# A change to a kernel

A Trainium2 kernel in raw Bass. Each change is traced through the code before it is run; then its result is given, and at the end why.

## The inputs

From the reference program:

~~~python
kernel_name = 'mk_gnn_preln_d1_gnn_r8_6732b0'
~~~

The reference program's inputs, by name, type and shape:

~~~text
x: float32 [12500, 256]
src: int32 [212500]
dst: int32 [212500]
edge_attr_128: float32 [212500, 128]
node_vec1: float32 [12500, 1]
node_vec1_n2: float32 [12500, 1]
L0_gnn_z_in: float32 [512, 256]
L0_gnn_z_out: float32 [512, 256]
L0_gnn_W_cent: float32 [1, 256]
L0_gnn_b_cent: float32 [256]
L0_gnn_W_vor: float32 [1, 256]
L0_gnn_b_vor: float32 [256]
L0_gnn_W_sum: float32 [128, 256]
L0_gnn_b_sum: float32 [256]
~~~

## The kernel

This version passes the check below. Parts that the changes do not touch are left out, as marked.

~~~python
from contextlib import ExitStack
import concourse.bass as bass
from concourse import mybir
ALU = mybir.AluOpType
AXIS = mybir.AxisListType
ACT = mybir.ActivationFunctionType
F32 = mybir.dt.float32
BF16 = mybir.dt.bfloat16
F16 = mybir.dt.float16
I32 = mybir.dt.int32
P = 128
TABLES = 0
QUAD = 4
LOAD_TILES = 5
EDGE_SLOTS = 6
NODE_P = 125
WIDE_P = 112
STORE_WINDOWS = 5
X_WINDOWS = 5
HEAD = 100
EPS = 1e-5
SEGMENT_QUADS = (25, 185, 130, 76)
ROW_GROUPS = (2, 2, 2, 2)
SORT_WINDOWS = 100
PIECE_SLOTS = 12
HOT_SLOTS = 9
PIECE_AHEAD = 3
PIECE_LAG = 5
PIECE_END = 6
ROWS_LOADED = 4
GROUPS_LOADED = 8
FOLD_LAG = (4, 6, 6, 2)
BANK_PIECES = (3, 3, 3, 1)
GATHERS = 15
GUEST_GATHERS = 18
GUEST_LEAD = 12
INDEX_RING = 8
HOT_RING = 5
COUNT_RING = 4
LOAD_AHEAD = 4
ROW_SLOTS = 55
REST_STORE = 6
REST_LOAD = 10
MARK = 2.0 ** 18
COUNT_LAG = 3
TURN_LAG = 4
PRODUCT_LAG = 5
ADD_LAG = 7
Z_LAG = 9
BACK = 28
BACK_LAG = 25
COUNTED = 2
BUDGET = 5.3
BACKLOG = 2.0
BASE = (0.7, 1.2, 2.5)
COST = {"keys": (8.0, 0.0, 0.0), "totals": (0.33, 0.35, 0.0), "starts": (2.0, 0.0, 0.0), "lists": (8.0, 2.0, 0.0),
        "hist": (0.7, 1.0, 0.0), "stats": (0.62, 0.0, 0.0), "degrees": (2.0, 0.0, 0.0), "indegrees": (0.3, 0.0, 0.0),
        "clear": (0.0, 0.0, 2.5), "node": (2.3, 0.0, 1.3), "piece2": (0.75, 0.66, 0.0)}
def gnn_kernel(nc, x, src, dst, edge, cent, vor, z_in, z_out, w_cent, b_cent, w_vor, b_vor, w_sum, b_sum,
               tables, out):
    N, D = x.shape
    E, F = edge.shape
    DEG = z_in.shape[0]
    KZ = DEG // P
    FULL = E // P
    REST = E - FULL * P
    NT = FULL + (REST > 0)
    NQ = -(-NT // QUAD)
    NW = N // NODE_P
    SW = SORT_WINDOWS
    LOC = NODE_P
    ROW, SUM, KEY = F + 2, F + 1, F + 1
    NTP = NQ * QUAD
    NLOAD = FULL // LOAD_TILES
    assert N == NW * NODE_P and NODE_P <= P and NW <= P and F == P and NW == SW
    assert NT % QUAD == 1 and REST > 0 and FULL % LOAD_TILES == 0 and DEG % P == 0
    assert NW % X_WINDOWS == 0 and DEG <= 2048 and sum(SEGMENT_QUADS) == NQ and SW * QUAD <= 512
    NS = len(SEGMENT_QUADS)
    CLEARS = 5
    GUESTS = NW - ROW_SLOTS
    assert GUESTS <= ROW_SLOTS and GUESTS % X_WINDOWS == 0 and ROW_SLOTS % X_WINDOWS == 0 and X_WINDOWS == STORE_WINDOWS
    batches = ((0, GUESTS), (GUESTS, NW))
    REST_PARTS = GUESTS // X_WINDOWS
    X_ORDER = list(range(ROW_SLOTS // X_WINDOWS, NW // X_WINDOWS)) + list(range(REST_PARTS, ROW_SLOTS // X_WINDOWS)) + list(
        range(REST_PARTS))
    order = [i * X_WINDOWS + w for i in X_ORDER for w in range(X_WINDOWS)]
    x_quad = [SEGMENT_QUADS[0] + 4 + 2 * j if i >= REST_PARTS else NQ for j, i in enumerate(X_ORDER)]
    out_quad = [0] * REST_PARTS
    quad0 = [sum(SEGMENT_QUADS[:s]) for s in range(NS + 1)]
    def segment_of(q):
        return max(s for s in range(NS) if quad0[s] <= q)
    edges_in = [(quad0[s + 1] - quad0[s]) * QUAD * P if s + 1 < NS else E - quad0[s] * QUAD * P for s in range(NS)]
    assert max(edges_in) + P < MARK and all(q * QUAD % LOAD_TILES == 0 for q in quad0[:NS])
    rows_in = [P * g for g in ROW_GROUPS]
    GMAX = max(ROW_GROUPS)
    pieces = [edges_in[s] // rows_in[s] + SW for s in range(NS)]
    piece0 = [sum(pieces[:s]) for s in range(NS + 1)]
    CMAX = max(pieces)
    assert CMAX <= 512
    area = [nc.dram_tensor(f"sorted{s}", (edges_in[s] + rows_in[s], ROW), F32).ap() for s in range(NS)]
    def tiles(q):
        return range(min(QUAD, NT - q * QUAD))
    def scattered(slot, n):
        return sum(1 for c in range(min(n, FULL)) if c // LOAD_TILES % EDGE_SLOTS == slot)
    key_chunks = [(0, 0, HEAD), (0, HEAD, NTP // 2), (0, NTP // 2, NT), (1, 0, NTP // 2), (1, NTP // 2, NT)]
    KEYS = len(key_chunks)
    SRC_KEYS = 3
    assert HEAD >= SEGMENT_QUADS[0] * QUAD
    side = [[] for _ in range(NQ)]
    todo = {"totals": [(segment_of(h), ("totals", h, 0)) for h in range(quad0[1], NQ)],
            "piece": [(s, ("piece", s, c)) for s in range(NS - 1) for c in range(pieces[s])],
            "hist": [(0, ("hist", n, 0)) for n in range(NQ)] + [(0, ("indegrees", 0, 0))],
            "node": [x for b, (j0, j1) in enumerate(batches) for x in [(0, ("degrees", b, 0))]
                     + [(0, ("node", j, (j > j0) + 2 * (j < j1))) for j in range(j0, j1 + 1)]],
            "stats": [(0, ("stats", j, 0)) for j in range(NW)]}
    KEYS1 = quad0[1] + KEYS - SRC_KEYS
    STATS0 = quad0[1] + 40
    backlog = [0.0, 0.0, 0.0]
    def cost(item):
        return COST[f"piece{ROW_GROUPS[item[1]]}" if item[0] == "piece" else item[0]]
    def put(q, item):
        side[q].append(item)
        for e in range(3):
            backlog[e] += cost(item)[e]
# ... lines 125 to 129 left out
    for i in range(SRC_KEYS, KEYS):
        put(quad0[1] + i - SRC_KEYS, ("keys", i, 0))
    for s in range(1, NS):
        put(quad0[s] - 4, ("starts", s, 0))
        put(quad0[s] + PIECE_LAG + 1, ("lists", s, 0))
    backlog = [0.0, 0.0, 0.0]
    for q in range(2, NQ):
        s = segment_of(q)
        for e in range(3):
            backlog[e] = max(0.0, backlog[e] + BASE[e] - BUDGET)
        left = [x for x in todo["totals"] if x[0] == s + 1]
        if left and q >= quad0[s] + (6 if s == 0 else 10):
            for _ in range(min(-(-len(left) // max(1, quad0[s + 1] - 4 - q)), len(left))):
                put(q, todo["totals"].pop(0)[1])
        ready = max((o for o in range(NS - 1) if q >= quad0[o + 1] + PIECE_LAG), default=-1)
        left = [x for x in todo["piece"] if x[0] <= ready]
        if left:
            end = quad0[ready + 2] + PIECE_LAG if ready + 2 < NS else NQ + PIECE_END
            for _ in range(min(-(-len(left) // max(1, end - q)), len(left))):
                put(q, todo["piece"].pop(0)[1])
        for _ in range(2):
            j = NW - len(todo["stats"])
            if j < NW and q >= (STATS0 if j < GUESTS else max(x_quad[j // X_WINDOWS], STATS0) + 12):
                put(q, todo["stats"].pop(0)[1])
        for line in ("hist", "node"):
            while q >= KEYS1 and todo[line]:
                kind, b, part = todo[line][0][1]
                if kind == "degrees" and NW - len(todo["stats"]) < (GUESTS, NW)[b]:
                    break
                if max(backlog[e] + min(COST[kind][e], BUDGET) for e in range(3)) > BUDGET + BACKLOG:
                    break
                put(q, todo[line].pop(0)[1])
                if kind == "node" and part % 2 and b % X_WINDOWS == 0 and b <= GUESTS:
                    out_quad[b // X_WINDOWS - 1] = q + REST_STORE
                    x_quad[X_ORDER.index(b // X_WINDOWS - 1)] = q + REST_LOAD
# ... lines 165 to 167 left out
    after = [x[1] for kind in ("piece", "hist", "node") for x in todo[kind]]
    side_ahead = [side[q] for q in range(PIECE_AHEAD, NQ)]
    side_ahead = [sum(side[0:PIECE_AHEAD + 1], [])] + side_ahead[1:] + [after] + [[] for _ in range(PIECE_AHEAD - 1)]
    assert len(side_ahead) == NQ
    ahead = pieces[NS - 1] - SW
    tail_adds = sorted([(4 + w * (ahead + 20) // ROW_SLOTS if w < ROW_SLOTS
                         else ahead + BACK_LAG + (w - ROW_SLOTS) * (NW - BACK_LAG - 5) // GUESTS, "z_in", w) for w in range(NW)]
                       + [(ahead + ADD_LAG + w, "product", w) for w in range(NW)]
                       + [(ahead + Z_LAG + w, "z_out", w) for w in range(NW)])
# ... lines 177 to 179 left out
    step_of = {(kind, w): at for at, kind, w in tail_adds}
    lead = {g: step_of[g] - ahead if n < GUEST_GATHERS else GUEST_LEAD for n, g in enumerate(guests)}
    z_order = sorted(guests + others, key=lambda g: (step_of[g] - lead.get(g, 0), g[0] == "z_out"))
    ring_of = {g: (ring, n, order_) for ring, order_ in enumerate((others, guests)) for n, g in enumerate(order_)}
    store_start = list(range(0, SW - STORE_WINDOWS + 1, STORE_WINDOWS)) + [SW - 2, SW]
    with ExitStack() as ctx:
        def sb(name, shape, dt=F32):
            return ctx.enter_context(nc.sbuf_tensor(name, shape, dt))
        def sem(name):
            return ctx.enter_context(nc.semaphore(name))
# ... lines 190 to 205 left out
        normed = gate_normed[:, 4 * D:6 * D].rearrange("p (b n) -> p b n", b=2)
        hot_w = sb("hot_w", [P, HOT_RING, 2, SW, 2], BF16)
        hot_t = sb("hot_t", [P, COUNT_RING, 2, SW, 2], BF16)
        z_places = ([z_rows[:, i, :] for i in range(GATHERS)],
                    [area_[:, i * D:(i + 1) * D] for area_ in (dst_parts[:, :, :].rearrange("p k t -> p (k t)").bitcast(F32),
                                                               key_f, gate_normed) for i in range(GUEST_GATHERS // 3)])
        ident = sb("ident", [P, P])
        before_b = sb("before_b", [P, P], BF16)
        after_b = sb("after_b", [P, P], BF16)
        unmark_b = sb("unmark_b", [P, P], BF16)
        ones_b = sb("ones_b", [P, P], BF16)
        ones_f = sb("ones_f", [P, 1])
        mark_col = sb("mark_col", [P, 1])
# ... lines 219 to 222 left out
        iota_c = sb("iota_c", [P, CMAX], F16)
        junk = sb("junk", [P, QUAD, SW], BF16)
        pos_f = sb("pos_f", [P, 4, QUAD])
        pos_i = sb("pos_i", [P, INDEX_RING, QUAD], I32)
        counts = sb("counts", [P, max(SW * QUAD, CMAX)])
        upto = sb("upto", [P, max(SW * QUAD, CMAX)])
        start_of = sb("start_of", [P, 2, SW * QUAD])
        lists = sb("lists", [P, 5, SW])
        n_int = sb("n_int", [P, 2, SW], I32)
        cols = sb("cols", [P, 2])
        row_f = counts[:, 0:CMAX]
        step = upto[:, 0:CMAX]
        row_i = sb("row_i", [P, CMAX], I32)
        wkey = sb("wkey", [P, 2, CMAX])
        piece_ring = sb("piece_ring", [P, PIECE_SLOTS, GMAX, ROW])
        hot_n = sb("hot_n", [P, HOT_SLOTS, GMAX, LOC])
        sumT = hot_t[:, :, :, :, :].rearrange("p b g w t -> p (b g w t)").bitcast(F32)[:, 0:2 * LOC].rearrange("p (b n) -> p b n", b=2)
        vec_cols = sb("vec_cols", [P, 2, NW])
        rows_b = sb("rows_b", [P, 5, D])
        w_sb = sb("w_sb", [P, D])
        stats = sb("stats", [P, 2, 6])
        meanvar = sb("meanvar", [P, NW, 2])
        rstd = sb("rstd", [P, 3, NW])
        shift = sb("shift", [P, NW])
        deg_i = sb("deg_i", [P, NW], I32)
        out_i = sb("out_i", [P, NW], I32)
        fill = piece_ring[:, 0, :, :].rearrange("p k f -> p (k f)")
        iota_n = piece_ring[:, 1, :, :].rearrange("p k f -> p (k f)")[:, 0:P]
        bank = [ctx.enter_context(nc.psum_tensor(f"bank{i}", [P, 512], F32)) for i in range(8)]
        ps_rank = bank[0][:, 0:SW * QUAD]
        ps_total = bank[1]
        ps_piece = [[bank[2], bank[3]] if s == 0 else [bank[2], bank[3], bank[5]] for s in range(NS)]
        iota_ps = bank[4][:, 0:LOC]
        iota_pair = bank[4][:, P:P + LOC].bitcast(BF16).rearrange("p (n t) -> p n t", t=2)
        ps_in_count = bank[5][0:LOC, 0:NW]
        ps_sumT = bank[0:2]
        ps_y = bank[6:8]
        ps_gate = bank[7][0:NODE_P, 0:2 * D]
        s_src_in = sem("s_src_in")
        s_dst_in = sem("s_dst_in")
        s_const_in = sem("s_const_in")
        s_fill_out = sem("s_fill_out")
        s_edge = [sem(f"s_edge{i}") for i in range(EDGE_SLOTS)]
        s_edge_last = sem("s_edge_last")
        s_x = [sem(f"s_x{i}") for i in range(NW // X_WINDOWS)]
        s_scatter = [sem(f"s_scatter{i}") for i in range(EDGE_SLOTS)]
        s_scatter_last = sem("s_scatter_last")
        s_piece_in = [sem(f"s_piece_in{i}") for i in range(PIECE_SLOTS)]
        s_z_row = ([sem(f"s_z_row{i}") for i in range(GATHERS)], [sem(f"s_z_guest{i}") for i in range(GUEST_GATHERS)])
        s_out = [sem(f"s_out{i}") for i in range(REST_PARTS)]
        s_out_late = sem("s_out_late")
        s_guest = [sem(f"s_guest{i}") for i in range(REST_PARTS)]
        s_made = sem("s_made")
        s_cleared = sem("s_cleared")
        s_acc_clear = sem("s_acc_clear")
        s_keys = sem("s_keys")
        s_chain = sem("s_chain")
        s_hot_t = sem("s_hot_t")
        s_snap = sem("s_snap")
        s_sumT = sem("s_sumT")
        s_sumT_sb = sem("s_sumT_sb")
        s_total = sem("s_total")
        s_starts = sem("s_starts")
        s_list_row = sem("s_list_row")
        s_list_col = sem("s_list_col")
        s_step = sem("s_step")
        s_first_row = sem("s_first_row")
        s_first_taken = sem("s_first_taken")
        s_window_of = sem("s_window_of")
        s_lists = sem("s_lists")
        s_hot_w = sem("s_hot_w")
        s_rank = sem("s_rank")
        s_pos = sem("s_pos")
        s_based = sem("s_based")
        s_index = sem("s_index")
        s_row_key = sem("s_row_key")
        s_hot_n = sem("s_hot_n")
        s_piece = sem("s_piece")
        s_summed = sem("s_summed")
        s_hot = sem("s_hot")
        s_count = sem("s_count")
        s_mean = sem("s_mean")
        s_var = sem("s_var")
        s_root = sem("s_root")
        s_deg = sem("s_deg")
        s_in_deg = sem("s_in_deg")
        s_out_deg = sem("s_out_deg")
        s_pre = sem("s_pre")
        s_norm = sem("s_norm")
        s_gate = sem("s_gate")
        s_node = sem("s_node")
        s_y = sem("s_y")
        s_bias = sem("s_bias")
        s_y_bank = sem("s_y_bank")
        s_added = sem("s_added")
        def piece_sums(s, c):
            many = BANK_PIECES[s]
            place = c % many
            return ps_piece[s][c // many % len(ps_piece[s])][0:LOC, place * SUM:(place + 1) * SUM]
        def pieces_of_bank(s, c):
            many = BANK_PIECES[s]
            return min((c // many + 1) * many, pieces[s])
        def by_partition(ap):
            return ap.rearrange("(p w) d -> p w d", w=NW)
        def wait_scattered(eng, n):
            for slot in range(EDGE_SLOTS):
                if scattered(slot, n):
                    eng.wait_ge(s_scatter[slot], 16 * scattered(slot, n))
            if n > FULL:
                eng.wait_ge(s_scatter_last, 16)
        def loaded(engine, ap, top):
            return nc.values_load_multi_w_load_instructions(
                ap, engines=[engine], min_val=0, max_val=top,
                skip_runtime_bounds_check_because="the lists hold numbers that are clamped to this range when they are made")[1]
        class Rows:
            def __init__(self, eng, engine, s):
                self.eng, self.engine, self.s, self.values = eng, engine, s, []
            def load(self, c):
                eng, s = self.eng, self.s
                n = piece0[s] + c
                if c == 0:
                    eng.wait_ge(s_fill_out, 16 * NS)
                    wait_scattered(eng, min(quad0[s + 1] * QUAD, NT))
                    eng.wait_ge(s_lists, s + 1)
                if c % ROWS_LOADED == 0:
# ... lines 348 to 357 left out
        def _(sp):
            sp.dma_start(src_i[:, 0:FULL], src[0:FULL * P].rearrange("(p t) -> p t", p=P)).then_inc(s_src_in, 16)
            def load_edges(g):
                if g >= EDGE_SLOTS:
                    sp.wait_ge(s_scatter[g % EDGE_SLOTS], 16 * LOAD_TILES * (g // EDGE_SLOTS))
                sp.dma_start(edge_ring[:, g % EDGE_SLOTS, :, 0:F],
                             edge[0:FULL * P, :].rearrange("(p t) f -> p t f", p=P)[
                                 :, g * LOAD_TILES:(g + 1) * LOAD_TILES, :]).then_inc(s_edge[g % EDGE_SLOTS], 16)
# ... lines 366 to 376 left out
            for k, v in enumerate((w_cent, w_vor, b_cent, b_vor, b_sum)):
                row = v if k < 2 else v.rearrange("(o d) -> o d", o=1)
                sp.dma_start(rows_b[:, k, :], row[0].partition_broadcast(P)).then_inc(s_const_in, 16)
            sp.dma_start(w_sb[:, :], w_sum).then_inc(s_const_in, 16)
            def x_windows(j):
                i = X_ORDER[j]
                w0, w1 = i * X_WINDOWS, (i + 1) * X_WINDOWS
                at = w0 % ROW_SLOTS
                if i < REST_PARTS:
                    sp.wait_ge(s_guest[i], 32)
                for p0, p1 in ((0, WIDE_P), (WIDE_P, NODE_P)):
                    sp.dma_start(base[p0:p1, at:at + X_WINDOWS, :], by_partition(x)[p0:p1, w0:w1, :]).then_inc(s_x[j], 16)
            def guests_out(i):
                w0 = ROW_SLOTS + i * X_WINDOWS
                sp.wait_ge(s_node, (i + 1) * X_WINDOWS)
                for p0, p1 in ((0, WIDE_P), (WIDE_P, NODE_P)):
                    sp.dma_start(by_partition(out)[p0:p1, w0:w0 + X_WINDOWS, :],
                                 base[p0:p1, i * X_WINDOWS:(i + 1) * X_WINDOWS, :]).then_inc(s_guest[i], 16)
            def guests_in(i):
                w0 = ROW_SLOTS + i * X_WINDOWS
                sp.wait_ge(s_out[i], 32)
                for p0, p1 in ((0, WIDE_P), (WIDE_P, NODE_P)):
                    sp.dma_start(base[p0:p1, i * X_WINDOWS:(i + 1) * X_WINDOWS, :],
                                 by_partition(out)[p0:p1, w0:w0 + X_WINDOWS, :]).then_inc(s_guest[i], 16)
            rows = [Rows(sp, mybir.EngineType.SP, s) for s in range(NS)]
            for q in range(NQ):
                for g in range(EDGE_SLOTS, NLOAD):
                    if -(-(g - EDGE_SLOTS + 1) * LOAD_TILES // QUAD) + LOAD_AHEAD == q:
                        load_edges(g)
                if q == x_quad[0]:
# ... lines 407 to 425 left out
        def _(pool):
            g = nc.gpsimd
            g.iota(pid[:, :], pattern=[[0, 1]], base=0, channel_multiplier=1,
                   allow_small_or_imprecise_dtypes=True).then_inc(s_made, 1)
            g.iota(iota_n[:, :], pattern=[[1, P]], base=0, channel_multiplier=0,
                   allow_small_or_imprecise_dtypes=True).then_inc(s_made, 1)
            g.iota(iota_h[:, :, :], pattern=[[1, LOC], [0, 2]], base=0, channel_multiplier=0,
                   allow_small_or_imprecise_dtypes=True).then_inc(s_made, 1)
            g.iota(iota_c[:, :], pattern=[[1, CMAX]], base=0, channel_multiplier=0,
                   allow_small_or_imprecise_dtypes=True).then_inc(s_made, 1)
            for q in range(NQ):
                pool.wait_ge(s_index, q + 1)
                for t in tiles(q):
                    c = q * QUAD + t
                    index = pos_i[:, q % INDEX_RING, t:t + 1]
                    rows = area[segment_of(q)][:, :]
                    if c < FULL:
# ... lines 443 to 445 left out
                        g.indirect_dma_start(rows, bass.IndirectOffsetOnAxis(index, 0), edge_ring[:, slot, at, :],
                                             None).then_inc(s_scatter[slot], 16)
                    else:
                        pool.wait_ge(s_row_key, NLOAD + 1)
                        g.indirect_dma_start(rows, bass.IndirectOffsetOnAxis(index[0:REST, :], 0),
# ... lines 451 to 466 left out
        def _(dve):
            v = nc.vector
            chained = [0]
            def mark(ins):
                chained[0] += 1
                ins.then_inc(s_chain, 1)
                return chained[0]
            def need(count):
                dve.wait_ge(s_chain, count)
            def link(ins):
                need(mark(ins))
# ... lines 478 to 486 left out
            v.memset(zero_col[:, :], 0.0)
            v.memset(ones_b[:, :], 1.0).then_inc(s_cleared, 1)
            link(v.memset(ones_f[:, :], 1.0))
            dve.wait_ge(s_made, 2)
            v.tensor_scalar(ident[:, :], iota_n[:, 0:P], pid[:, :], None, ALU.is_equal)
            v.tensor_scalar(unmark_b[:, :], iota_n[:, 0:P], pid[:, :], -MARK, ALU.is_equal, ALU.mult)
            v.tensor_scalar(after_b[:, :], iota_n[:, 0:P], pid[:, :], None, ALU.is_le)
            link(v.tensor_scalar(junk[:, :, :].rearrange("p t n -> p (t n)")[:, 0:P], iota_n[:, 0:P], pid[:, :], MARK,
                                 ALU.is_equal, ALU.mult))
            v.scalar_tensor_tensor(out=before_b[:, :], in0=iota_n[:, 0:P], scalar=pid[:, :],
                                   in1=junk[:, :, :].rearrange("p t n -> p (t n)")[:, 0:P],
                                   op0=ALU.is_gt, op1=ALU.add)
            v.tensor_copy(iota_ps, iota_n[:, 0:LOC])
            dve.wait_ge(s_made, 3)
            link(v.tensor_copy(bank[4][:, P:P + LOC], iota_h[:, :, :].rearrange("p n t -> p (n t)").bitcast(F32)))
            link(v.tensor_scalar(valid[:, 0:1], pid[:, :], float(REST), None, ALU.is_lt))
            link(v.tensor_scalar(valid[:, 1:2], valid[:, 0:1], -1.0, None, ALU.add))
            def keys(i):
                k, c0, c1 = key_chunks[i]
                whole = (src_i, dst_i)[k][:, c0:c1]
                quot, rest, over = (work[:, (2 + j) * NTP + c0:(2 + j) * NTP + c1] for j in range(3))
                work_i = work[:, 5 * NTP + c0:5 * NTP + c1].bitcast(I32)
                dve.wait_ge((s_src_in, s_dst_in)[k], 32)
                link(v.tensor_scalar(rest, whole, -(NW - 1) / 2, 1.0 / NW, ALU.add, ALU.mult))
                link(v.tensor_copy(work_i, rest))
                link(v.tensor_copy(quot, work_i))
                link(v.scalar_tensor_tensor(out=rest, in0=quot, scalar=-float(NW), in1=whole, op0=ALU.mult, op1=ALU.add))
                link(v.tensor_scalar(over, rest, float(NW), None, ALU.is_ge))
                link(v.tensor_tensor(quot, quot, over, ALU.add))
                link(v.scalar_tensor_tensor(out=rest, in0=over, scalar=-float(NW), in1=rest, op0=ALU.mult, op1=ALU.add))
                if k == 0:
                    v.scalar_tensor_tensor(out=key_f[:, c0:c1], in0=rest, scalar=256.0, in1=quot,
                                           op0=ALU.mult, op1=ALU.add)
                full = min(c1, FULL) - c0
                to = (src_w[:, :], dst_parts[:, 1, :])[k]
                if k == 1:
                    v.tensor_copy(dst_parts[:, 0, c0:c1], quot)
                if c1 > FULL:
                    v.tensor_scalar(to[:, FULL:NT], rest[:, full:full + 1], valid[:, 0:1], valid[:, 1:2],
                                    ALU.mult, ALU.add)
                v.tensor_copy(to[:, c0:c0 + full], rest[:, 0:full]).then_inc(s_keys, 1)
                dve.wait_ge(s_keys, i + 1)
            def hot_tiles(to, keys_, h, n):
                part = keys_[:, h * QUAD:(h + 1) * QUAD].rearrange("p (g t) -> p g t", g=2)
                return v.tensor_tensor(to, part.unsqueeze(2).to_broadcast([P, 2, n, 2]),
                                       iota_pair[:, 0:n, :].unsqueeze(1).to_broadcast([P, 2, n, 2]), ALU.is_equal)
            def totals(h):
                if h >= COUNT_RING:
                    dve.wait_ge(s_total, h - COUNT_RING + 1)
                hot_tiles(hot_t[:, h % COUNT_RING, :, :, :], src_w, h, SW).then_inc(s_hot_t, 1)
            def by_window(ap):
                return ap.rearrange("p (g w t) -> p w g t", g=2, t=2)
            def starts(s):
                dve.wait_ge(s_total, quad0[s + 1])
                if s >= 2:
                    dve.wait_ge(s_rank, quad0[s - 1] + 1)
                many = counts[:, 0:SW * QUAD]
                v.tensor_copy(many.rearrange("p (w g t) -> p w g t", g=2, t=2),
                              by_window(ps_total[:, 0:SW * QUAD])).then_inc(s_snap, 1)
                dve.wait_ge(s_snap, s + 1)
                link(v.tensor_tensor_scan(upto[:, 0:SW * QUAD], ones_f[:, 0:1].to_broadcast([P, SW * QUAD]),
                                           many, 0.0, ALU.mult, ALU.add))
                v.tensor_tensor(start_of[:, s % 2, :], upto[:, 0:SW * QUAD], many, ALU.subtract).then_inc(s_starts, 1)
                dve.wait_ge(s_starts, s + 1)
            def make_lists(s):
                b = s % 2
                C = pieces[s]
                first = start_of[:, b, :].rearrange("p (w t) -> p w t", t=QUAD)[:, :, 0]
                many, ends, begins, origin, change = (lists[:, i, :] for i in range(5))
                v.tensor_scalar(n_int[:, 0, SW - 1:SW], first[:, SW - 1:SW], -1.0, edges_in[s] + rows_in[s] - 1.0,
                                ALU.mult, ALU.add)
                link(v.scalar_tensor_tensor(out=n_int[:, 0, 0:SW - 1], in0=first[:, 1:SW], scalar=rows_in[s] - 1.0,
                                            in1=first[:, 0:SW - 1], op0=ALU.add, op1=ALU.subtract))
                link(v.tensor_scalar(n_int[:, 1, :], n_int[:, 0, :], -rows_in[s], None, ALU.bitwise_and))
                link(v.tensor_scalar(many, n_int[:, 1, :], 1.0 / rows_in[s], 1.0, ALU.mult, ALU.max))
                link(v.tensor_tensor_scan(ends, ones_f[:, 0:1].to_broadcast([P, SW]), many, 0.0, ALU.mult, ALU.add))
                link(v.tensor_tensor(begins, ends, many, ALU.subtract))
                link(v.scalar_tensor_tensor(out=origin, in0=begins, scalar=-float(rows_in[s]), in1=first,
                                            op0=ALU.mult, op1=ALU.add))
                v.tensor_copy(change[:, 0:1], origin[:, 0:1])
                v.tensor_tensor(change[:, 1:SW], origin[:, 1:SW], origin[:, 0:SW - 1], ALU.subtract).then_inc(s_list_row, 1)
                dve.wait_ge(s_list_col, s + 1)
# ... lines 569 to 581 left out
            def piece(s, c):
                n = piece0[s] + c
                if c == 0:
                    dve.wait_ge(s_lists, s + 1)
                dve.wait_ge(s_piece_in[n % PIECE_SLOTS], 16 * (n // PIECE_SLOTS + 1))
                if n >= HOT_SLOTS:
                    dve.wait_ge(s_piece, n - HOT_SLOTS + 1)
                G = ROW_GROUPS[s]
                v.scalar_tensor_tensor(out=hot_n[:, n % HOT_SLOTS, 0:G, :],
                                       in0=iota_ps.unsqueeze(1).to_broadcast([P, G, LOC]),
                                       scalar=wkey[:, s % 2, c:c + 1],
                                       in1=piece_ring[:, n % PIECE_SLOTS, 0:G, KEY:ROW].to_broadcast([P, G, LOC]),
                                       op0=ALU.add, op1=ALU.is_equal).then_inc(s_hot_n, 1)
                lag = FOLD_LAG[s]
                if c >= lag:
                    fold(s, c - lag)
                if c == pieces[s] - 1:
                    for k in range(lag):
                        fold(s, c - lag + 1 + k)
            groups = []
            def fold(s, c):
                n = piece0[s] + c
                if n == 0:
                    dve.wait_ge(s_acc_clear, CLEARS)
                if c % GROUPS_LOADED == 0:
                    groups[:] = loaded(mybir.EngineType.DVE, row_i[64 + 32 * (s % 2):65 + 32 * (s % 2),
                                                                   c:min(c + GROUPS_LOADED, pieces[s])], SW - 1)
                dve.wait_ge(s_piece, piece0[s] + pieces_of_bank(s, c))
                if n > 0:
                    dve.wait_ge(s_summed, n)
                to = acc[0:LOC, bass.ds(groups[c % GROUPS_LOADED], 1), :].rearrange("p o f -> p (o f)")
                v.tensor_tensor(to, piece_sums(s, c), to, ALU.add).then_inc(s_summed, 1)
            def hist(h):
                b = h % COUNT_RING
                if h >= COUNT_RING:
                    dve.wait_ge(s_count, h - COUNT_RING + 1)
                hot_tiles(hot_dl[:, b, :, :, :], dst_parts[:, 1, :], h, NW)
                hot_tiles(hot_dh[:, b, :, :, :], dst_parts[:, 0, :], h, LOC).then_inc(s_hot, 1)
            def indegrees():
                dve.wait_ge(s_count, NQ)
                v.tensor_scalar(deg_i[0:LOC, :], ps_in_count, DEG - 1.0, None, ALU.min).then_inc(s_in_deg, 1)
            def stat(w):
                if w % X_WINDOWS == 0:
                    dve.wait_ge(s_x[w // X_WINDOWS], 32)
                if w >= 2:
                    dve.wait_ge(s_mean, w - 1)
                link(v.bn_stats(stats[0:NODE_P, w % 2, :], base[0:NODE_P, order[w] % ROW_SLOTS, :]))
                v.bn_aggr(meanvar[0:NODE_P, w, :], stats[0:NODE_P, w % 2, :]).then_inc(s_mean, 1)
                if w + 1 in (GUESTS, NW):
                    w0 = 0 if w < GUESTS else GUESTS
                    dve.wait_ge(s_mean, w + 1)
                    v.tensor_scalar(rstd[0:NODE_P, 0, w0:w + 1], meanvar[0:NODE_P, w0:w + 1, 1], EPS, None,
                                    ALU.add).then_inc(s_var, 1)
            def degrees(b):
                ws = slice(*batches[b])
                dve.wait_ge(s_root, b + 1)
                link(v.reciprocal(rstd[0:NODE_P, 2, ws], rstd[0:NODE_P, 1, ws]))
                v.scalar_tensor_tensor(out=shift[0:NODE_P, ws], in0=meanvar[0:NODE_P, ws, 0], scalar=-1.0,
                                       in1=rstd[0:NODE_P, 2, ws], op0=ALU.mult, op1=ALU.mult).then_inc(s_deg, 1)
                dve.wait_ge(s_const_in, 16 * 8)
            def node_args(w):
                b = w % 2
                if w >= 2:
                    dve.wait_ge(s_node, w - 1)
                for k in range(2):
                    last = v.scalar_tensor_tensor(out=gate[0:NODE_P, b, k * D:(k + 1) * D], in0=rows_b[0:NODE_P, k, :],
                                                  scalar=vec_cols[0:NODE_P, k, order[w]:order[w] + 1], in1=rows_b[0:NODE_P, 2 + k, :],
                                                  op0=ALU.mult, op1=ALU.add)
                    if k == 0:
                        yield
                last.then_inc(s_pre, 1)
                yield
# ... lines 654 to 666 left out
            def node(w, parts):
                works = ([node_args(w)] if parts >= 2 else []) + ([node_sum(w - 1)] if parts % 2 else [])
                while works:
                    works = [x for x in works if next(x, "done") != "done"]
            def count_out(i):
                w0, w1 = i * COUNTED, (i + 1) * COUNTED
                dve.wait_ge(s_summed, piece0[NS - 1] + ahead + w1)
                v.tensor_scalar(out_i[0:NODE_P, w0:w1], acc[0:NODE_P, w0:w1, F], DEG - 1.0, None,
                                ALU.min).then_inc(s_out_deg, 1)
            def add_to_row(kind, w):
                row = base[0:NODE_P, w % ROW_SLOTS, :]
                if w >= ROW_SLOTS:
                    dve.wait_ge(s_guest[(w - ROW_SLOTS) // X_WINDOWS], 64)
                before = [added[kind_, w] for kind_ in ("z_in", "product", "z_out") if added[kind_, w] < added[kind, w]]
                if before:
                    dve.wait_ge(s_added, max(before))
                if kind == "product":
                    dve.wait_ge(s_y, w + 1)
                    last = v.tensor_tensor(row, ps_y[w % 2][0:NODE_P, 0:D], row, ALU.add)
                else:
                    ring, n, _ = ring_of[kind, w]
                    places = z_places[ring]
                    dve.wait_ge(s_z_row[ring][n % len(places)], 16 * (n // len(places) + 1))
                    last = v.tensor_tensor(row, places[n % len(places)][0:NODE_P, :], row, ALU.add)
                last.then_inc(s_added, 1)
            def hot_rows(q):
                if q >= HOT_RING:
                    dve.wait_ge(s_based, q - HOT_RING + 1)
                hot_tiles(hot_w[:, q % HOT_RING, :, :, :], src_w, q, SW).then_inc(s_hot_w, 1)
            keys(0)
            for h in range(quad0[1]):
                totals(h)
            starts(0)
            hot_rows(0)
            dve.wait_ge(s_made, 4)
            for q in range(NQ):
                if q + 1 < NQ:
                    hot_rows(q + 1)
                for what, s, i in side[q] + (after if q == NQ - 1 else []):
                    if what == "keys":
                        keys(s)
                    elif what == "totals":
                        totals(s)
                    elif what == "starts":
                        starts(s)
                    elif what == "lists":
                        make_lists(s)
                    elif what == "hist":
                        hist(s)
                    elif what == "stats":
                        stat(s)
                    elif what == "degrees":
                        degrees(s)
                    elif what == "node":
                        node(s, i)
                    elif what == "indegrees":
                        indegrees()
                    elif what == "piece":
                        piece(s, i)
            dve.wait_ge(s_node, NW)
            for c in range(pieces[NS - 1] + Z_LAG):
                if c < pieces[NS - 1]:
                    piece(NS - 1, c)
                i, late = divmod(c - ahead - COUNT_LAG - COUNTED + 1, COUNTED)
                if late == 0 and 0 <= i < NW // COUNTED:
                    count_out(i)
                for at, kind, w in tail_adds:
                    if at == c:
                        add_to_row(kind, w)
        @block.scalar
        def _(act):
            a = nc.scalar
            act.wait_ge(s_cleared, 1)
            act.dma_start(src_i[0:REST, FULL:NT], src[FULL * P:E].rearrange("(p t) -> p t", t=1)).then_inc(s_src_in, 16)
            act.dma_start(dst_i[0:REST, FULL:NT], dst[FULL * P:E].rearrange("(p t) -> p t", t=1)).then_inc(s_dst_in, 16)
            def positions(q):
                act.wait_ge(s_rank, q + 1)
                act.wait_ge(s_pos, q)
                part = ps_rank.rearrange("p (g w t) -> p g w t", g=2, t=2)
                for t in range(QUAD):
                    last = a.activation(junk[:, t, :], part[:, t // 2, :, t % 2], ACT.Relu, bias=mark_col[:, :],
                                        accum_out=pos_f[:, q % 4, t:t + 1])
                last.then_inc(s_pos, 1)
            def index(q):
                if q >= INDEX_RING:
                    c0 = (q - INDEX_RING) * QUAD
                    for load in sorted({c // LOAD_TILES for c in range(c0, c0 + QUAD)}):
                        act.wait_ge(s_scatter[load % EDGE_SLOTS], 16 * LOAD_TILES * (load // EDGE_SLOTS + 1))
                act.wait_ge(s_pos, q + 1)
                a.activation(pos_i[:, q % INDEX_RING, :], pos_f[:, q % 4, :], ACT.Copy).then_inc(s_index, 1)
            def row_keys(g):
                act.wait_ge(s_keys, 1 if (g + 1) * LOAD_TILES <= HEAD else SRC_KEYS)
                act.wait_ge(s_edge[g % EDGE_SLOTS], 16 * (g // EDGE_SLOTS + 1))
                a.activation(edge_ring[:, g % EDGE_SLOTS, :, KEY], key_f[:, g * LOAD_TILES:(g + 1) * LOAD_TILES],
                             ACT.Copy).then_inc(s_row_key, 1)
            def copy_sum(n):
                act.wait_ge(s_sumT, n + 1)
                if n >= 2:
                    act.wait_ge(s_y, n - 1)
                a.activation(sumT[:, n % 2, :], ps_sumT[n % 2][:, 0:LOC], ACT.Copy).then_inc(s_sumT_sb, 1)
            def store(i):
                w0, w1 = store_start[i:i + 2]
                at = w0 % ROW_SLOTS
                act.wait_ge(s_added, max(added["z_out", w] for w in range(w0, w1)))
                for p0, p1 in ((0, WIDE_P), (WIDE_P, NODE_P)):
                    act.dma_start(by_partition(out)[p0:p1, w0:w1, :], base[p0:p1, at:at + w1 - w0, :]).then_inc(
                        s_out[i] if i < REST_PARTS else s_out_late, 16)
            row_keys(0)
            row_keys(1)
            for q in range(NQ):
                positions(q)
                index(q)
                for g in range(2, NLOAD):
                    if max(0, -(-g * LOAD_TILES // QUAD) - 1) == q:
                        row_keys(g)
                if q == NQ - 2:
                    act.wait_ge(s_edge_last, 16)
                    a.activation(edge_last[:, KEY:ROW], key_f[:, FULL:NT], ACT.Copy).then_inc(s_row_key, 1)
                for what, s, i in side[q] + (after if q == NQ - 1 else []):
                    if what == "degrees":
                        ws = slice(*batches[s])
# ... lines 788 to 793 left out
                    elif what == "node" and i >= 2:
                        b, w = s % 2, s
                        if s in (0, GUESTS):
                            act.wait_ge(s_deg, 1 if s == 0 else 2)
                        if s >= 2:
                            act.wait_ge(s_node, s - 1)
# ... lines 800 to 805 left out
            def bias(w):
                act.wait_ge(s_summed, piece0[NS - 1] + ahead + w + 1)
                if w == 0:
                    act.wait_ge(s_y_bank, 1)
                elif w >= 2:
                    act.wait_ge(s_added, added["product", w - 2])
                a.activation(ps_y[w % 2][0:NODE_P, 0:D], rows_b[0:NODE_P, 4, :], ACT.Identity,
                             scale=acc[0:NODE_P, w, F:SUM]).then_inc(s_bias, 1)
# ... lines 814 to 823 left out
        def _(pe):
            t_ = nc.tensor
            def add_totals(h, hot):
                s = segment_of(h)
                if h == quad0[s] and s > 0:
                    pe.wait_ge(s_lists, s)
                    pe.wait_ge(s_snap, s)
                return t_.matmul(ps_total[:, 0:SW * QUAD], ones_b[:, :], hot.rearrange("p g w t -> p (g w t)"),
                                 start=(h == quad0[s]), stop=(h == quad0[s + 1] - 1))
            def totals(h):
                pe.wait_ge(s_hot_t, h + 1)
                add_totals(h, hot_t[:, h % COUNT_RING, :, :, :]).then_inc(s_total, 1)
            def make_lists(s):
                C = pieces[s]
                pe.wait_ge(s_list_row, s + 1)
                pe.wait_ge(s_snap, s + 1)
                t_.matmul(ps_total[0:SW, 0:1], lists[0:1, 2, :], ones_f[0:1, 0:1], start=True, stop=True)
                t_.matmul(ps_total[0:SW, 1:2], lists[0:1, 4, :], ones_f[0:1, 0:1], start=True,
                          stop=True).then_inc(s_list_col, 1)
                pe.wait_ge(s_step, s + 1)
                t_.matmul(ps_total[:, 0:C], cols[0:SW, 1:2].to_broadcast([SW, P]), step[0:SW, 0:C], start=True,
                          stop=True).then_inc(s_first_row, 1)
                pe.wait_ge(s_first_taken, s + 1)
                t_.matmul(ps_total[:, 0:C], ones_f[0:SW, 0:1].to_broadcast([SW, P]), step[0:SW, 0:C], start=True,
                          stop=True).then_inc(s_window_of, 1)
            def rank(q):
                s = segment_of(q)
                if q == quad0[s]:
                    pe.wait_ge(s_starts, s + 1)
                    t_.matmul(ps_rank, ident[:, :], start_of[:, s % 2, :].rearrange("p (w g t) -> p g w t", g=2, t=2),
                              start=True, stop=True)
                pe.wait_ge(s_hot_w, q + 1)
                hot = hot_w[:, q % HOT_RING, :, :, :].rearrange("p g w t -> p (g w t)")
                t_.matmul(ps_rank, before_b[:, :], hot, start=False, stop=True,
                          skip_group_check=True).then_inc(s_rank, 1)
            def rebase(q):
                pe.wait_ge(s_pos, q + 1)
                hot = hot_w[:, q % HOT_RING, :, :, :].rearrange("p g w t -> p (g w t)")
                t_.matmul(ps_rank, after_b[:, :], hot, start=False, stop=False, skip_group_check=True)
                t_.matmul(ps_rank, unmark_b[:, :], hot, start=False, stop=True, skip_group_check=True).then_inc(s_based, 1)
            def piece(s, c):
                n = piece0[s] + c
                many, banks = BANK_PIECES[s], len(ps_piece[s])
                pe.wait_ge(s_hot_n, n + 1)
                if c % many == 0:
                    if c >= many * banks:
                        pe.wait_ge(s_summed, n - many * (banks - 1))
                    elif s > 0:
                        pe.wait_ge(s_summed, piece0[s])
                    if s == 1 and c == 0:
                        pe.wait_ge(s_in_deg, 1)
                to = piece_sums(s, c)
                for k in range(ROW_GROUPS[s]):
                    last = t_.matmul(to, hot_n[:, n % HOT_SLOTS, k, :], piece_ring[:, n % PIECE_SLOTS, k, 0:SUM], start=(k == 0),
                                     stop=(k == ROW_GROUPS[s] - 1))
                last.then_inc(s_piece, 1)
            def turn(w):
                pe.wait_ge(s_summed, piece0[NS - 1] + ahead + w + 1)
                if w >= 2:
                    pe.wait_ge(s_sumT_sb, w - 1)
                t_.matmul(ps_sumT[w % 2][:, 0:LOC], acc[0:NODE_P, w, 0:F], ident[0:NODE_P, 0:LOC],
                          start=True, stop=True).then_inc(s_sumT, 1)
            def product(n):
                if n == 0:
                    pe.wait_ge(s_in_deg, 1)
                    pe.wait_ge(s_node, NW)
                pe.wait_ge(s_sumT_sb, n + 1)
                pe.wait_ge(s_bias, n + 1)
                t_.matmul(ps_y[n % 2][0:NODE_P, 0:D], sumT[:, n % 2, :], w_sb[:, :], start=False, stop=True,
                          skip_group_check=True).then_inc(s_y, 1)
            def count(h):
                b = h % COUNT_RING
                pe.wait_ge(s_hot, h + 1)
                for t in tiles(h):
                    last = t_.matmul(ps_in_count, hot_dh[:, b, t // 2, :, t % 2], hot_dl[:, b, t // 2, :, t % 2],
                                     start=(h == 0 and t == 0), stop=(h == NQ - 1 and t == len(tiles(h)) - 1))
                last.then_inc(s_count, 1)
            for h in range(quad0[1]):
                totals(h)
            for q in range(NQ):
                rank(q)
                for what, s, i in side[q] + (after if q == NQ - 1 else []):
                    if what == "totals":
                        totals(s)
                    elif what == "lists":
                        make_lists(s)
                    elif what == "hist":
                        count(s)
                    elif what == "piece":
                        piece(s, i)
                rebase(q)
            pe.wait_ge(s_in_deg, 1)
            pe.wait_ge(s_node, NW)
            for b in range(2):
                last = t_.matmul(ps_y[b][0:NODE_P, 0:D], ident[:, 0:NODE_P], rows_b[:, 4, :], start=True, stop=True)
            last.then_inc(s_y_bank, 1)
            for c in range(pieces[NS - 1] + PRODUCT_LAG):
                if c < pieces[NS - 1]:
                    piece(NS - 1, c)
                if c >= ahead + PRODUCT_LAG:
                    product(c - ahead - PRODUCT_LAG)
                if ahead + TURN_LAG <= c < pieces[NS - 1] + TURN_LAG:
                    turn(c - ahead - TURN_LAG)
_INS = ['x', 'src', 'dst', 'edge_attr_128', 'node_vec1', 'node_vec1_n2', 'L0_gnn_z_in', 'L0_gnn_z_out',
        'L0_gnn_W_cent', 'L0_gnn_b_cent', 'L0_gnn_W_vor', 'L0_gnn_b_vor', 'L0_gnn_W_sum', 'L0_gnn_b_sum']
def kernel(**inputs):
    import numpy as _np
    import concourse.bacc as _bacc
    from concourse import mybir as _mybir
    from concourse.bass_utils import run_bass_kernel_spmd as _run
    nc = _bacc.Bacc("TRN2", target_bir_lowering=False, num_devices=1)
    arrays, aps = {}, {}
    for name in _INS:
        a = _np.ascontiguousarray(inputs[name])
        arrays[f"in_{name}_dram"] = a
        aps[name] = nc.dram_tensor(f"in_{name}_dram", a.shape, _mybir.dt.from_np(a.dtype), kind="ExternalInput").ap()
    n, d = inputs['x'].shape
    f = inputs['edge_attr_128'].shape[1]
    out = nc.dram_tensor("out_0_dram", (n, d), _mybir.dt.float32, kind="ExternalOutput").ap()
    tables = [nc.dram_tensor(f"table{t}", (n // NODE_P * P, f), _mybir.dt.float32).ap() for t in range(TABLES)]
# ... lines 944 to 946 left out
    r = _run(nc, [arrays], core_ids=[0])
    return r.results[0]["out_0_dram"]
~~~

## The check

Each version is built for the chip and then run in the instruction-level simulator with its race detector on. The run must end, and the outputs must be finite and agree with the reference within bounds. A version can fail by a data race, a semaphore race, a deadlock, NaN or inf, wrong values, a read of memory that it has not written, or a refusal by the build. The simulator fills memory that was never written with NaN and refuses most reads of bytes that still belong to an earlier tile.

## Change 1, to the kernel above

~~~diff
--- before.py
+++ after.py
@@ -52,7 +52,7 @@
 COUNTED = 2
 BUDGET = 5.3
 BACKLOG = 2.0
-BASE = (0.7, 1.2, 2.5)
+BASE = (0.7, 1.5, 2.5)
 COST = {"keys": (8.0, 0.0, 0.0), "totals": (0.33, 0.35, 0.0), "starts": (2.0, 0.0, 0.0), "lists": (8.0, 2.0, 0.0),
         "hist": (0.7, 1.0, 0.0), "stats": (0.62, 0.0, 0.0), "degrees": (2.0, 0.0, 0.0), "indegrees": (0.3, 0.0, 0.0),
         "clear": (0.0, 0.0, 2.5), "node": (2.3, 0.0, 1.3), "piece2": (0.75, 0.66, 0.0)}
@@ -249,7 +249,7 @@
         fill = piece_ring[:, 0, :, :].rearrange("p k f -> p (k f)")
         iota_n = piece_ring[:, 1, :, :].rearrange("p k f -> p (k f)")[:, 0:P]
         bank = [ctx.enter_context(nc.psum_tensor(f"bank{i}", [P, 512], F32)) for i in range(8)]
-        ps_rank = bank[0][:, 0:SW * QUAD]
+        ps_rank = [b[:, 0:SW * QUAD] for b in (bank[0], bank[6])]
         ps_total = bank[1]
         ps_piece = [[bank[2], bank[3]] if s == 0 else [bank[2], bank[3], bank[5]] for s in range(NS)]
         iota_ps = bank[4][:, 0:LOC]
@@ -293,7 +293,6 @@
         s_hot_w = sem("s_hot_w")
         s_rank = sem("s_rank")
         s_pos = sem("s_pos")
-        s_based = sem("s_based")
         s_index = sem("s_index")
         s_row_key = sem("s_row_key")
         s_hot_n = sem("s_hot_n")
@@ -539,7 +538,7 @@
             def starts(s):
                 dve.wait_ge(s_total, quad0[s + 1])
                 if s >= 2:
-                    dve.wait_ge(s_rank, quad0[s - 1] + 1)
+                    dve.wait_ge(s_rank, quad0[s - 1] + 2)
                 many = counts[:, 0:SW * QUAD]
                 v.tensor_copy(many.rearrange("p (w g t) -> p w g t", g=2, t=2),
                               by_window(ps_total[:, 0:SW * QUAD])).then_inc(s_snap, 1)
@@ -691,7 +690,7 @@
                 last.then_inc(s_added, 1)
             def hot_rows(q):
                 if q >= HOT_RING:
-                    dve.wait_ge(s_based, q - HOT_RING + 1)
+                    dve.wait_ge(s_rank, q - HOT_RING + 3)
                 hot_tiles(hot_w[:, q % HOT_RING, :, :, :], src_w, q, SW).then_inc(s_hot_w, 1)
             keys(0)
             for h in range(quad0[1]):
@@ -742,7 +741,7 @@
             def positions(q):
                 act.wait_ge(s_rank, q + 1)
                 act.wait_ge(s_pos, q)
-                part = ps_rank.rearrange("p (g w t) -> p g w t", g=2, t=2)
+                part = ps_rank[q % 2].rearrange("p (g w t) -> p g w t", g=2, t=2)
                 for t in range(QUAD):
                     last = a.activation(junk[:, t, :], part[:, t // 2, :, t % 2], ACT.Relu, bias=mark_col[:, :],
                                         accum_out=pos_f[:, q % 4, t:t + 1])
@@ -848,19 +847,23 @@
                           stop=True).then_inc(s_window_of, 1)
             def rank(q):
                 s = segment_of(q)
+                to = ps_rank[q % 2]
+                def hot(h):
+                    return hot_w[:, h % HOT_RING, :, :, :].rearrange("p g w t -> p (g w t)")
                 if q == quad0[s]:
                     pe.wait_ge(s_starts, s + 1)
-                    t_.matmul(ps_rank, ident[:, :], start_of[:, s % 2, :].rearrange("p (w g t) -> p g w t", g=2, t=2),
+                if q >= 2:
+                    pe.wait_ge(s_pos, q - 1)
+                if q < quad0[s] + 2:
+                    t_.matmul(to, ident[:, :], start_of[:, s % 2, :].rearrange("p (w g t) -> p g w t", g=2, t=2),
                               start=True, stop=True)
+                else:
+                    t_.matmul(to, after_b[:, :], hot(q - 2), start=False, stop=False, skip_group_check=True)
+                    t_.matmul(to, unmark_b[:, :], hot(q - 2), start=False, stop=False, skip_group_check=True)
+                if q > quad0[s]:
+                    t_.matmul(to, ones_b[:, :], hot(q - 1), start=False, stop=False, skip_group_check=True)
                 pe.wait_ge(s_hot_w, q + 1)
-                hot = hot_w[:, q % HOT_RING, :, :, :].rearrange("p g w t -> p (g w t)")
-                t_.matmul(ps_rank, before_b[:, :], hot, start=False, stop=True,
-                          skip_group_check=True).then_inc(s_rank, 1)
-            def rebase(q):
-                pe.wait_ge(s_pos, q + 1)
-                hot = hot_w[:, q % HOT_RING, :, :, :].rearrange("p g w t -> p (g w t)")
-                t_.matmul(ps_rank, after_b[:, :], hot, start=False, stop=False, skip_group_check=True)
-                t_.matmul(ps_rank, unmark_b[:, :], hot, start=False, stop=True, skip_group_check=True).then_inc(s_based, 1)
+                t_.matmul(to, before_b[:, :], hot(q), start=False, stop=True, skip_group_check=True).then_inc(s_rank, 1)
             def piece(s, c):
                 n = piece0[s] + c
                 many, banks = BANK_PIECES[s], len(ps_piece[s])
@@ -911,7 +914,6 @@
                         count(s)
                     elif what == "piece":
                         piece(s, i)
-                rebase(q)
             pe.wait_ge(s_in_deg, 1)
             pe.wait_ge(s_node, NW)
             for b in range(2):
~~~

### Trace

1. The hunks, in order.
- `BASE` second entry 1.2 to 1.5: shifts host-side placement of `hist` and `node` items in `side`.
- `ps_rank` becomes two views, `bank[0]` and `bank[6]`, 400 columns each.
- `s_based` is removed.
- `starts`: wait becomes `s_rank >= quad0[s-1]+2`.
- `hot_rows`: wait moves from `s_based` to `s_rank >= q-HOT_RING+3`.
- `positions`: reads `ps_rank[q % 2]`.
- `rank`: new accumulation over two banks, with a new `s_pos` wait and a `ones_b` product.
- `rebase` and its call are removed, and with them `pe.wait_ge(s_pos, q + 1)`.

2. Constants: `SEGMENT_QUADS` gives `quad0 = [0, 25, 210, 340, 416]`, so NQ = 416 and the last quad is 415, which is odd. NW = 100, `GUESTS` = 45, `ROW_SLOTS` = 55. NT = 1661, FULL = 1660, NLOAD = 332.

3. Does the two-bank arithmetic give the same numbers? q=0, bank 0: start + before·hot(0). q=1, bank 6: `q < quad0[s] + 2`, so start with `start=True`, then ones·hot(0), then before·hot(1). q=2, bank 0: adds after·hot(0) and unmark·hot(0), which completes hot(0) because `is_gt` and `is_le` together cover all ones and MARK cancels; then ones·hot(1) and before·hot(2). q=3, bank 6 completes hot(1), adds ones·hot(2) and before·hot(3). At q=25, bank 6 is refilled by `start=True` from `start_of[:, 1]`; at q=26, bank 0 likewise, plus ones·hot(25). Each sum holds every earlier quad once. Values stay below about 2·MARK, exact in fp32, and the hot entries and `ones_b` are exact in bf16. The Trainium skill says a first matmul clears the written bits of the whole bank on the quadrants it writes, and later ones add; only this group uses the bank then. The numbers agree.

4. Are the new operands legal? `ones_b` is [P, P] BF16, already the stationary operand of `add_totals`, written before any totals under `s_cleared` and the later `s_hot_t` chain. Output is 400 fp32 columns, below 512. Legal.

5. Is hot_w overwritten too early? Quad q takes the slot of q-5. Its last reader is rank(q-3), which uses `hot(q - 2)` with q-3-2 = q-5. The wait is `s_rank >= q-2`, reached when rank(q-3) finishes. For q=5: needs 3, that is rank(2), which reads hot(0). That closes exactly, since matmuls complete in program order.

6. Is start_of overwritten too early? starts(2) writes buffer 0, last read by rank(1). The wait is `s_rank >= quad0[1]+2 = 27`, past that. starts(3) writes buffer 1, last read by rank(26); it waits for 212. Closed. starts(1) writes buffer 1 for the first time.

7. Can the moved waits deadlock? At iteration q the vector queue calls `hot_rows(q + 1)` and needs rank(q-2). That sits on the tensor queue after side items of q-3, which the vector queue has already issued. rank(q) needs `s_pos >= q-1`, positions(q-2), after scalar side items of q-3, whose vector halves are also earlier. Positions(q) needs rank(q). The final `starts` waits, at side[quad0[s]-4], need 27 and 212 from quads 206 and 336. No cycle shows.

8. Bank conflicts within the loop: rank(q) writes bank q%2 after `s_pos >= q-1`, so positions(q-2), the previous reader, has ended. Positions(q) starts after `s_rank >= q+1`. While ACT reads bank 0 for q=2, PE may write bank 6 for q=3. The skill says distinct banks may be used together. Clean inside the loop.

9. Who else uses bank 6? `ps_y = bank[6:8]`, so `ps_y[0]` is bank 6. Its first write is on PE after the loop: `t_.matmul(ps_y[b][0:NODE_P, 0:D], ident..., rows_b..., start=True, stop=True)` with b=0. The waits before it are `pe.wait_ge(s_in_deg, 1)` and `pe.wait_ge(s_node, NW)`. The last reader of bank 6 is positions(415), since 415 % 2 = 1. Does PE wait for `s_pos` 416? Its last `s_pos` wait is in rank(415): `pe.wait_ge(s_pos, 414)`, which covers positions(413) only. The removed `rebase(415)` held the wait for 416.

10. Might `s_node >= 100` imply positions(415)? That holds only if the last node items fall in side[415] or `after`. Estimate: stats begin at STATS0 = 65, two per quad, so degrees 0 falls near quad 90. Vector slack per quad is 4.6, with hist near 2.8 per quad costing about 2.0, pieces 0.75 and totals 0.33; roughly 0.7 node per quad remains, so 45 nodes end near quad 160. `x_quad` is +10 and stats +12 more, then the other 55 nodes end near 225 to 260. The new BASE value trims PE slack from 4.1 to 3.8, slowing hist a little. Nodes end far before 415. `s_in_deg` follows hist, also early. Neither semaphore says anything of positions(415).

11. Might the pieces in `after` order it? They belong to segment 2: 360 pieces spread to NQ + 6, so some two dozen fall in `after`. PE waits on `s_hot_n`, and DVE on `s_piece_in`. Loading segment 2 waits `wait_scattered(quad0[3] * QUAD)`, tiles up to quad 339. The last edge load, g=331, waits for load 325, tiles to 1629, so quad 407. That reaches at most `s_index` 408, still short of 416. `fold` waits on `s_piece` and `s_summed`, neither from ACT. hot_rows(415) needs `s_rank` 413. Segment 3 pieces do need all scatters, but they come after the bank 6 matmul. Parts of the load code and of the Pool block are left out and could add an order; nothing printed does.

12. Bank 0 in the tail: positions(414) reads it, and `turn(0)` writes it only after segment 3 pieces are summed, which needs every scatter and so `s_index` 416. Ordered. The contrast leaves bank 6 as the one open tail access.

13. Weighing: arithmetic, ring reuse and waits inside the loop close. The open fault is ACT's read of bank 6 in positions(415) against PE's `s_y_bank` matmul into `ps_y[0]`, with no semaphore between them. Running the trailing pieces in between may separate them in time, but that is no order. A race detector is expected to report it; the remaining doubt is an ordering in the unprinted loading code.

Verdict before the run: it fails with a data race (chance of passing: 24 in 100).

### Result

The version failed with a data race.

~~~text
PsumBankConflict: PSUM bank conflict (core 0): PE WRITE(bank6) and the earlier Activation READ(bank6) both use PSUM bank 6, partitions 0-31, and nothing orders them: the earlier instruction is Activation instruction #2621 and engine PE is only synchronized with Activation instructions through #2609.
Prior Instruction I-46112 : ACT Activation out=[dt.bfloat16@junk_set+300:[[400, 128], [1, 100]], dt.float32@pos_f_set+15:[[16, 128], [1, 1]]] in=[dt.float32@bank6_set+201:[[512, 128], [2, 100]], dt.float32@mark_col_set:[[1, 128], [1, 1]], 1, 0] func=ActivationFunctionType.Relu  update:S[s_pos]++1
Current Instruction I-55480 :  PE Matmult wait:S[s_node]>=100 out=[dt.float32@bank6_set:[[512, 125], [1, 256]]] in=[dt.float32@rows_b_set+1024:[[1280, 128], [1, 256]], dt.float32@ident_set:[[128, 128], [1, 125]]] start_tensor_calc=True stop_tensor_calc=True tile_size=(128, 128) tile_position=(0, 0) 
~~~

## Trying a fix

Step 9 found it. The PE write to bank6 is the b=0 matmul into `ps_y[0]`; the Activation read, junk offset 300 and `pos_f` offset 15, is the last slice of positions(415). PE has only `s_pos` 414, so it needs `s_pos` 416 first.

~~~diff
--- before.py
+++ after.py
@@ -917,4 +917,5 @@
             pe.wait_ge(s_in_deg, 1)
             pe.wait_ge(s_node, NW)
+            pe.wait_ge(s_pos, NQ)
             for b in range(2):
                 last = t_.matmul(ps_y[b][0:NODE_P, 0:D], ident[:, 0:NODE_P], rows_b[:, 4, :], start=True, stop=True)
~~~

`s_pos` reaches NQ = 416 only when positions(415) has finished, so both readers of the rank banks end before `ps_y[0]` and `turn(0)` write them. The removed `rebase(415)` waited for the same count at the same place in the queue, after rank(415) and the trailing pieces, so no new deadlock is expected. A second fault in the tail, hidden so far, or an alias in left-out lines remains possible. Chance of passing: 90 in 100.

The patched version passed the check.

The run confirms that one added wait orders the bank's handover in the simulator; the patched version was not run on a chip. The patch cures the fault and keeps the two-bank scheme. It gives up any overlap of the last `positions` with the matmuls that follow the wait. The same wait directly orders bank 0 before `turn(0)`, which step 12 had found ordered already; the printed lines show no other place to mend.

## Why change 1 failed

The deciding rule is the check's: two engines may not use one quadrant (32 partitions) of one PSUM bank with nothing ordering them. The Trainium skill's PSUM page says that such accesses, when simultaneous, raise `PSUM_COLLISION` and spoil the read. Before the change `ps_rank` lay on bank 0 alone, and `rebase` held the final wait. A chip has the same missing order; whether the two overlap there is not run.

The trace in hindsight. The forecast before the first run was right, and step 9 decided it.

Step 5 is loose at a segment's start: when `q-3` is the first or second quad of a later segment, `rank(q-3)` does not read `hot(q-5)`. The last reader is then an earlier `rank`, so the wait is more than enough.

Step 6 names the last readers of `start_of` wrongly. For buffer 0 it leaves out `make_lists(0)`, which also reads `start_of[:, 0, :]`; the place of that call is on left-out lines. For buffer 1 its conclusion holds by the printed lines. `rank(26)` is not the last reader of buffer 1: `make_lists(1)`, at `side[31]` on the vector queue, reads `start_of[:, b, :]` after `hot_rows(32)` has waited for `s_rank` 30. `starts(3)` comes later on that same queue, after those linked reads, so nothing is overwritten early.

Step 10 was an estimate of where the node items fall, and step 11 left open the unprinted loading and Pool code. The message settles both for this pair: even at the matmul that waits for `s_node`, the tensor engine is not synchronized with the last read. That the patched version passes with one added wait supports the conclusions of steps 3 to 8 in the simulator. It does not test step 12, because the added wait orders bank 0 as well.

To carry over. When a ping-pong buffer takes a PSUM bank that a later phase also writes, find which iteration reads that bank last and check that the later writer is ordered after that very iteration, by its own wait or through other waits, especially if a removed block held the final wait.
